# A change to a kernel

A Trainium2 kernel in raw Bass. Each change is traced through the code before it is run; then its result is given, and at the end why.

## The inputs

From the reference program:

~~~python
kernel_name = 'mk_gnn_ffn_d4_gnn_r32_06ce2b'
~~~

The reference program's inputs, by name, type and shape:

~~~text
x: float32 [3125, 256]
src: int32 [50000]
dst: int32 [50000]
edge_attr_50: float32 [50000, 50]
edge_type_8: int32 [50000]
edge_weight: float32 [50000]
node_vec: float32 [3125]
L0_gnn_weight: float32 [8, 8192]
L0_ffn_gate_w: float32 [256, 16]
L0_ffn_gate_b: float32 [16]
L0_ffn_w1: float32 [16, 256, 512]
L0_ffn_b1: float32 [16, 512]
L0_ffn_w2: float32 [16, 512, 256]
L0_ffn_b2: float32 [16, 256]
L0_ffn_gamma: float32 [256]
L0_ffn_beta: float32 [256]
L1_gnn_gat_w: float32 [256, 256]
L1_gnn_gat_a_src: float32 [4, 64]
L1_gnn_gat_a_tgt: float32 [4, 64]
L1_gnn_gat_b: float32 [256]
L1_gnn_ln_local_g: float32 [256]
L1_gnn_ln_local_b: float32 [256]
L1_gnn_ln_global_g: float32 [256]
L1_gnn_ln_global_b: float32 [256]
L1_gnn_ln2_g: float32 [256]
L1_gnn_ln2_b: float32 [256]
L1_gnn_in_proj_w: float32 [512, 256]
L1_gnn_conv_w: float32 [256, 4]
L1_gnn_conv_b: float32 [256]
L1_gnn_x_proj_w: float32 [48, 256]
L1_gnn_dt_proj_w: float32 [256, 16]
L1_gnn_dt_proj_b: float32 [256]
L1_gnn_A_log: float32 [256, 16]
L1_gnn_D_param: float32 [256]
L1_gnn_out_proj_w: float32 [256, 256]
L1_gnn_wl: float32 [256, 256]
L1_gnn_wg: float32 [256, 256]
L1_gnn_ff1_w: float32 [512, 256]
L1_gnn_ff1_b: float32 [512]
L1_gnn_ff2_w: float32 [256, 512]
L1_gnn_ff2_b: float32 [256]
L1_ffn_W_gat: float32 [256, 16]
L1_ffn_att_src: float32 [4, 4]
L1_ffn_att_dst: float32 [4, 4]
L1_ffn_b_gat: float32 [16]
L1_ffn_ln_gamma: float32 [16]
L1_ffn_ln_beta: float32 [16]
L1_ffn_W1: float32 [4, 256, 512]
L1_ffn_b1: float32 [4, 512]
L1_ffn_W2: float32 [4, 512, 256]
L1_ffn_b2: float32 [4, 256]
L1_ffn_edge_index: int32 [2, 32768]
L2_gnn_W: float32 [8, 256, 32]
L2_gnn_a: float32 [8, 64]
L2_ffn_gate_w: float32 [256, 8]
L2_ffn_gate_b: float32 [8]
L2_ffn_w1: float32 [8, 256, 1024]
L2_ffn_b1: float32 [8, 1024]
L2_ffn_w2: float32 [8, 1024, 256]
L2_ffn_b2: float32 [8, 256]
L3_gnn_mlp_w1: float32 [50, 256]
L3_gnn_mlp_b1: float32 [256]
L3_gnn_mlp_w2: float32 [256, 256]
L3_gnn_mlp_b2: float32 [256]
L3_gnn_lin1_w: float32 [256, 256]
L3_gnn_lin2_w: float32 [256, 256]
L3_gnn_lin2_b: float32 [256]
L3_gnn_lin_w: float32 [256, 256]
L3_gnn_lin_b: float32 [256]
L3_ffn_router_w1: float32 [256, 128]
L3_ffn_router_b1: float32 [128]
L3_ffn_router_w2: float32 [128, 6]
L3_ffn_router_b2: float32 [6]
L3_ffn_expert_w1: float32 [6, 256, 256]
L3_ffn_expert_b1: float32 [6, 256]
L3_ffn_expert_w2: float32 [6, 256, 256]
L3_ffn_expert_b2: float32 [6, 256]
L3_ffn_expert_w3: float32 [6, 256, 256]
L3_ffn_expert_b3: float32 [6, 256]
~~~

## The kernel

This version passes the check below. Parts that the changes do not touch are left out, as marked.

~~~python
import math
from contextlib import ExitStack
import numpy as np
import concourse.bass as bass
from concourse import mybir
ALU = mybir.AluOpType
ACT = mybir.ActivationFunctionType
AX_X = mybir.AxisListType.X
F32 = mybir.dt.float32
I32 = mybir.dt.int32
BF16 = mybir.dt.bfloat16
RMAX = bass.bass_isa.ReduceOp.max
ds = bass.ds
N, D, E = 3125, 256, 50000
# ... lines 15 to 21 left out
BLK = NGB * G
# ... lines 23 to 29 left out
def stage(k):
    return Stage(k)
# ... lines 32 to 44 left out
    def sb(self, name, shape, dt=F32):
        self.k.uid += 1
        return self.ctx.enter_context(self.nc.sbuf_tensor(f"{name}_{self.k.uid}", shape, dt))
    def ps(self, name, shape, dt=F32):
        self.k.uid += 1
        return self.ctx.enter_context(self.nc.psum_tensor(f"{name}_{self.k.uid}", shape, dt))
    def sem(self, name):
        self.k.uid += 1
        s = self.nc.alloc_semaphore(f"{name}_{self.k.uid}")
        self.sems.append(s)
        return s
# ... lines 56 to 59 left out
        self.eng, self.sem, self.n = eng, sem, 0
    def step(self, ins):
        self.n += 1
        ins.then_inc(self.sem, 1)
    def wait(self):
        self.eng.wait_ge(self.sem, self.n)
    def link(self, ins):
        self.step(ins)
        self.wait()
# ... lines 69 to 79 left out
        made, loaded = s.sem("made"), s.sem("loaded")
        with s.block() as block:
            @block.sync
            def _(sp):
                for q, name in enumerate(("dst_c", "src_c", "type_c")):
                    sp.dma_start(edge[:, q, :], a[name]).then_inc(loaded, 16)
                sp.dma_start(edge_w[:], a["weight_c"]).then_inc(loaded, 16)
                sp.dma_start(small[:], a["ffn_dst"].rearrange("(p c) -> p c", p=128)).then_inc(loaded, 16)
                for lo, hi in SPLIT:
                    sp.dma_start(k.x[lo:hi, :, :], x_rows[lo:hi, :, :]).then_inc(loaded, 16)
                sp.wait_ge(loaded, 16 * 7)
# ... lines 91 to 103 left out
        dst_f, t_of, lo, whole = (s.sb(n, [128, ECP]) for n in ("dst_f", "t_of", "lo", "whole"))
# ... lines 105 to 107 left out
        tri, before, ones = s.sb("tri", [128, 128], BF16), s.sb("before", [KC, 4, EC], BF16), s.sb("ones_b", [128, 128], BF16)
        tot, wide = s.sb("tot", [KC, NT, 4], BF16), s.sb("wide", [KC, 3, 4, 128], BF16)
        cnt, part, nb, end, base, one = (s.sb(n, [128, NT]) for n in ("cnt", "part", "nb", "end", "base", "one"))
# ... lines 111 to 115 left out
        w, row = s.sb("w_rel", [128, 2, REL, 128]), s.sb("row", [P, 3, REL, D])
        ps, ps_pos, ps_s = s.ps("ps", [P, 4, 512]), s.ps("ps_pos", [128, 2, 512]), s.ps("ps_s", [128, 512])
        made, cast, chain, hot, lows = (s.sem(n) for n in ("made", "cast", "chain", "hot", "lows"))
        tot_mm, tot_sb, cnt_mm, wide_done, pos_mm, pos_used, owned = (s.sem(n) for n in ("tot_mm", "tot_sb", "cnt_mm", "wide_done", "pos_mm", "pos_used", "owned"))
        zeroed, w_in, mm, evac, out = (s.sem(n) for n in ("zeroed", "w_in", "mm", "evac", "out"))
        stored = [s.sem(f"stored{j}") for j in range(3)]
# ... lines 122 to 264 left out
def normalise_all(k, rows, cols, eps=EPS):
# ... lines 266 to 271 left out
        ps = s.ps("turned", [128, 4, 512])
        chain, var, sd, rows_done, turned, copied = (s.sem(n) for n in ("chain", "var", "sd", "rows_done", "turned", "copied"))
# ... lines 274 to 290 left out
            def _(act):
                act.wait_ge(var, 1)
                nc.scalar.activation(veps[:], veps[:], ACT.Sqrt).then_inc(sd, 1)
                for t in range(NT):
                    act.wait_ge(turned, t + 1)
                    nc.scalar.activation(cols[:, :, t * P:(t + 1) * P],
                                         ps[:, t % 4, 0:2 * P].rearrange("p (c n) -> p c n", c=2), ACT.Copy).then_inc(copied, 1)
            @block.tensor
            def _(pe):
                for t in range(NT):
                    pe.wait_ge(rows_done, t + 1)
                    if t >= 4:
                        pe.wait_ge(copied, t - 3)
                    nc.tensor.transpose(ps[:, t % 4, 0:P], rows[:, t, 0:128], k.ident[0:P, 0:P])
                    nc.tensor.transpose(ps[:, t % 4, P:2 * P], rows[:, t, 128:256], k.ident[0:P, 0:P]).then_inc(turned, 1)
# ... lines 306 to 308 left out
    R = 3
# ... lines 310 to 415 left out
    width, row = D + heads, D + H2
    R = 4
    CH, CB = NGB // 8, BLK // 8
# ... lines 419 to 421 left out
        ps = s.ps("ps", [P, G, 512])
        msg_in = [s.sem(f"msg_in{b}") for b in range(R)]
        mm, same_done, added, ready = (s.sem(n) for n in ("mm", "same", "added", "ready"))
# ... lines 425 to 438 left out
            both = s.sb("both", [128, G, H2])
# ... lines 440 to 628 left out
            def _(dve):
                nc.vector.tensor_tensor(k.x[:], k.x[:], agg[:], ALU.add).then_inc(done, 1)
# ... lines 631 to 638 left out
def gates(k, cols, gate, n_exp, w, bias, mode, router=None, scores=None, choice=None, also=()):
# ... lines 640 to 643 left out
        lg, tmp, oh1, oh2, rest = (sb3(n) for n in ("lg", "tmp", "oh1", "oh2", "rest"))
# ... lines 645 to 647 left out
        ps = s.ps("ps", [P, 512])
        w_in, mm, ramps, chain, to_act, from_act, moved = (s.sem(n) for n in ("w_in", "mm", "ramps", "chain", "to_act", "from_act", "moved"))
# ... lines 650 to 671 left out
            def _(pool):
                nc.gpsimd.iota(ramp[:], [[0, NT], [-1, L]], base=L, channel_multiplier=0, allow_small_or_imprecise_dtypes=True).then_inc(ramps, 1)
# ... lines 674 to 765 left out
        tot, pos, part = s.sb("tot", [P, NT + 1, L]), s.sb("pos", [P, NT, L]), s.sb("part", [P, NT, L])
# ... lines 767 to 780 left out
        made, chain, summed, mm, marked, found = (s.sem(n) for n in ("made", "chain", "summed", "mm", "marked", "found"))
# ... lines 782 to 856 left out
def fetch_rows(k, table, slot_i, wt, chosen, rows, norm=None, clean=None, out=None):
# ... lines 858 to 864 left out
        used, chain, added, stored = s.sem("used"), s.sem("chain"), s.sem("added"), s.sem("stored")
# ... lines 866 to 872 left out
            mask, const = s.sb("mask", [P, 3, STEP * D], mybir.dt.uint8), s.sb("const", [P, 3])
        with s.block() as block:
            @block.gpsimd
            def _(pool):
                for n in range(NT * chosen):
                    q, t = n // STEP % chosen, n // (STEP * chosen) * STEP + n % STEP
                    if n >= RING:
                        pool.wait_ge(used, n - RING + 1)
                    nc.gpsimd.indirect_dma_start(got[:, n % RING, :], None, table, bass.IndirectOffsetOnAxis(slot_i[:, q, t:t + 1], 0)).then_inc(got_in[n % RING], 16)
# ... lines 882 to 969 left out
        rows = s.sb("rows", [P, 2, TB, D])
# ... lines 971 to 979 left out
        w_in, rows_in, stored = ([s.sem(n + "0"), s.sem(n + "1")] for n in ("w_in", "rows_in", "stored"))
        t_mm, t_ev, h_mm, h_sb, o_mm, o_done, made = (s.sem(n) for n in ("t_mm", "t_ev", "h_mm", "h_sb", "o_mm", "o_done", "made"))
# ... lines 982 to 1087 left out
def experts(k, cols, gate, acc, x):
# ... lines 1089 to 1096 left out
    with stage(k) as s:
# ... lines 1098 to 1108 left out
        zeroed, h_mm, h_sb, o_mm, o_used, chain = (s.sem(n) for n in ("zeroed", "h_mm", "h_sb", "o_mm", "o_used", "chain"))
# ... lines 1110 to 1113 left out
        with s.block() as block:
# ... lines 1115 to 1129 left out
            def _(pe):
# ... lines 1131 to 1139 left out
                with pe.Fori(0, x.n // BU) as i:
                    for b in range(BU):
                        e = i * BU + b
                        with pe.Fori(0, NB) as blk:
# ... lines 1144 to 1148 left out
                            if FM:
# ... lines 1150 to 1152 left out
                                last, n_last = mid, FM
# ... lines 1154 to 1197 left out
def finish_norm(k, v, add=None, gamma=None, beta=None, to_x=True, width=D, also=()):
    nc = k.nc
    with stage(k) as s:
# ... lines 1201 to 1204 left out
        g_in, chain, var, sd, shifted, normed, scaled, moved = (s.sem(n) for n in ("g_in", "chain", "var", "sd", "shifted", "normed", "scaled", "moved"))
# ... lines 1206 to 1217 left out
            def _(act):
                act.wait_ge(var, 1)
                nc.scalar.activation(veps[:], veps[:], ACT.Sqrt).then_inc(sd, 1)
                act.wait_ge(shifted, 1)
                for t in range(NT):
                    nc.scalar.activation(v[:, t, :], v[:, t, :], ACT.Identity, bias=shift[:, t:t + 1], scale=rstd[:, t:t + 1]).then_inc(normed, 1)
# ... lines 1224 to 1253 left out
            def _(sp):
                for lo, hi in SPLIT:
                    sp.dma_start(out[lo:hi], in_[lo:hi]).then_inc(moved, 16)
                sp.wait_ge(moved, 32)
# ... lines 1258 to 1260 left out
        ps = s.ps("turned", [128, 4, 512])
# ... lines 1262 to 1264 left out
            def _(pe):
                for t in range(NT):
                    if t >= 4:
                        pe.wait_ge(copied, t - 3)
                    nc.tensor.transpose(ps[:, t % 4, 0:P], rows[:, t, 0:128], k.ident[0:P, 0:P])
                    nc.tensor.transpose(ps[:, t % 4, P:2 * P], rows[:, t, 128:256], k.ident[0:P, 0:P]).then_inc(turned, 1)
            @block.scalar
            def _(act):
                for t in range(NT):
                    act.wait_ge(turned, t + 1)
                    nc.scalar.activation(cols[:, :, t * P:(t + 1) * P],
                                         ps[:, t % 4, 0:2 * P].rearrange("p (c n) -> p c n", c=2), ACT.Copy).then_inc(copied, 1)
def project(k, cols, w, width, rows=None, table=None, also=()):
    nc = k.nc
    with stage(k) as s:
        w_sb = s.sb("w", [128, 2, width])
        row = s.sb("row", [P, 5, width]) if rows is None else rows
        at = (lambda t: row[:, t % 5, :]) if rows is None else (lambda t: row[:, t, :])
        ps = s.ps("ps", [P, 4, 512])
        w_in, mm, evac, moved = s.sem("w_in"), s.sem("mm"), s.sem("evac"), s.sem("moved")
        stored = [s.sem(f"stored{j}") for j in range(5)]
# ... lines 1286 to 1302 left out
            def _(pe):
                pe.wait_ge(w_in, 16)
                for t in range(NT):
                    if t >= 4:
                        pe.wait_ge(evac, t - 3)
                    nc.tensor.matmul(ps[:, t % 4, 0:width], cols[:, 0, t * P:(t + 1) * P], w_sb[:, 0, :], start=True, stop=False)
                    nc.tensor.matmul(ps[:, t % 4, 0:width], cols[:, 1, t * P:(t + 1) * P], w_sb[:, 1, :], start=False, stop=True).then_inc(mm, 1)
            @block.scalar
            def _(act):
                for t in range(NT):
                    if rows is None and t >= 5:
                        act.wait_ge(stored[t % 5], 32 * (t // 5))
                    act.wait_ge(mm, t + 1)
                    nc.scalar.activation(at(t), ps[:, t % 4, 0:width], ACT.Copy).then_inc(evac, 1)
# ... lines 1317 to 1323 left out
        a_in, chain, topped, out = (s.sem(n) for n in ("a_in", "chain", "topped", "out"))
        with s.block() as block:
            @block.sync
            def _(sp):
                sp.dma_start(a_sb[:, 0, :], a_src.partition_broadcast(P)).then_inc(a_in, 16)
                sp.dma_start(a_sb[:, 1, :], a_tgt.partition_broadcast(P)).then_inc(a_in, 16)
                sp.wait_ge(topped, 1)
                with nc.allow_non_contiguous_dma(reason="a few numbers a node"):
                    sp.dma_start(src_out, s_src[:]).then_inc(out, 16)
                sp.wait_ge(out, 16)
            @block.gpsimd
            def _(pool):
                pool.wait_ge(topped, 1)
                nc.gpsimd.partition_all_reduce(top_all[:], top[:], P, RMAX)
# ... lines 1338 to 1348 left out
def divide(k, agg, out, heads, eps, add=None, bias=None, width=D):
    nc = k.nc
    HD = width // heads
    with stage(k) as s:
        den, none = s.sb("den", [P, NT, heads]), s.sb("none", [P, NT, heads])
        b_sb = s.sb("bias", [P, width])
        low = s.sb("low", [P, NT, width]) if add is not None else None
        b_in, chain, lows, exps = (s.sem(n) for n in ("b_in", "chain", "lows", "exps"))
        with s.block() as block:
            @block.sync
            def _(sp):
                if bias is not None:
                    sp.dma_start(b_sb[:], bias.partition_broadcast(P)).then_inc(b_in, 16)
# ... lines 1362 to 1386 left out
            def _(act):
                if add is not None:
                    act.wait_ge(lows, 1)
                    nc.scalar.activation(low[:], low[:], ACT.Exp).then_inc(exps, 1)
def sort_nodes(k, rank_i, noise, also=()):
    nc = k.nc
    with stage(k) as s:
        before = s.sb("before", [P, P])
# ... lines 1395 to 1397 left out
        parts = s.sb("parts", [P, 3, NT])
        rank = s.sb("rank", [P, NT])
        in_, made, chain, keyed, out, back, moved = (s.sem(n) for n in ("in", "made", "chain", "keyed", "out", "back", "moved"))
        with s.block() as block:
# ... lines 1402 to 1415 left out
            def _(pool):
                nc.gpsimd.memset(before[:], 1.0).then_inc(made, 1)
                pool.wait_ge(made, 1)
                nc.gpsimd.affine_select(out=before[:], in_=before[:], compare_op=ALU.is_gt, fill=0.0, base=0,
                                        pattern=[[-1, P]], channel_multiplier=1).then_inc(made, 1)
            @block.vector
            def _(dve):
# ... lines 1423 to 1425 left out
                dve.sem_inc(keyed, 1)
# ... lines 1427 to 1439 left out
def permute(k, rows, dram, rank_i, scatter, also=()):
    nc = k.nc
    with stage(k) as s:
        moved, other = s.sem("moved"), s.sem("other")
        with s.block() as block:
            @block.sync
            def _(sp):
                for dst, src in also:
                    for lo, hi in SPLIT:
                        sp.dma_start(dst[lo:hi], src[lo:hi]).then_inc(other, 16)
                if also:
                    sp.wait_ge(other, 32 * len(also))
            @block.gpsimd
            def _(pool):
                for t in range(NT):
                    at = bass.IndirectOffsetOnAxis(rank_i[:, t:t + 1], 0)
                    if scatter:
                        nc.gpsimd.indirect_dma_start(dram, at, rows[:, t, :], None).then_inc(moved, 16)
                    else:
                        nc.gpsimd.indirect_dma_start(rows[:, t, :], None, dram, at).then_inc(moved, 16)
# ... lines 1460 to 1466 stand in the diff
    BLK = [(n0, min(500, N - n0)) for n0 in range(0, N, 500)]
    NBK = len(BLK)
    with stage(k) as s:
        w = s.sb("w", [128, 2, 2 * D])
        cw, cb = s.sb("cw", [128, 2, KW]), s.sb("cb", [128, 2])
        xp = s.sb("xp", [128, 2, N + KW - 1])
        wx = s.sb("wx", [128, 2, DT_ROW + DT_RANK])
        ps = s.ps("ps", [128, 4, 512])
        ps_d = s.ps("ps_d", [DT_ROW + DT_RANK, 2, 512])
        loaded, mm, evac, chain, convd, acted, dmm, dev = (s.sem(n) for n in ("loaded", "mm", "evac", "chain", "convd", "acted", "dmm", "dev"))
        with s.block() as block:
            @block.sync
            def _(sp):
                sp.dma_start(w[:], w_in.rearrange("(c p) f -> p c f", p=128)).then_inc(loaded, 16)
                sp.dma_start(cw[:], conv_w.rearrange("(c p) f -> p c f", p=128)).then_inc(loaded, 16)
# ... lines 1482 to 1493 stand in the diff
                        if n >= 4:
                            pe.wait_ge(evac, n - 3)
                        for c in range(2):
                            ins = nc.tensor.matmul(ps[:, n % 4, 0:m], w[:, c, o * 128:(o + 1) * 128], cols[:, c, n0:n0 + m], start=c == 0, stop=c == 1)
                        ins.then_inc(mm, 1)
                        n += 1
                pe.wait_ge(acted, 2)
                for q, (n0, m) in enumerate(BLK):
# ... lines 1502 to 1507 left out
            def _(act):
                n = 0
                for o in range(4):
                    for n0, m in BLK:
                        act.wait_ge(mm, n + 1)
                        if o < 2:
                            ins = nc.scalar.activation(xp[:, o, KW - 1 + n0:KW - 1 + n0 + m], ps[:, n % 4, 0:m], ACT.Copy)
                        else:
                            ins = nc.scalar.activation(z[:, o - 2, n0:n0 + m], ps[:, n % 4, 0:m], ACT.Silu)
                        ins.then_inc(evac, 1)
                        n += 1
                for c in range(2):
                    act.wait_ge(convd, c + 1)
                    nc.scalar.activation(xc[:, c, :], xc[:, c, :], ACT.Silu, bias=cb[:, c:c + 1]).then_inc(acted, 1)
                for q, (n0, m) in enumerate(BLK):
                    act.wait_ge(dmm, q + 1)
                    nc.scalar.activation(dbc[:, n0:n0 + m], ps_d[:, q % 2, 0:m], ACT.Copy).then_inc(dev, 1)
            @block.vector
# ... lines 1526 to 1532 stand in the diff
                    for q in range(1, KW):
                        ins = nc.vector.scalar_tensor_tensor(xc[:, h, :], xp[:, h, q:q + N], cw[:, h, q:q + 1], xc[:, h, :], ALU.mult, ALU.add)
# ... lines 1535 to 1713 stand in the diff
        w = s.sb("w", [128, 4, D])
        g = s.sb("g", [P, 2, D])
        ps = s.ps("ps", [P, 2, 512])
        w_in, mm, gated, chain = (s.sem(n) for n in ("w_in", "mm", "gated", "chain"))
        with s.block() as block:
            @block.sync
            def _(sp):
                sp.dma_start(w[:, 0:2, :], wa.rearrange("(c p) f -> p c f", p=128)).then_inc(w_in, 16)
                sp.dma_start(w[:, 2:4, :], wb.rearrange("(c p) f -> p c f", p=128)).then_inc(w_in, 16)
            @block.tensor
            def _(pe):
                pe.wait_ge(w_in, 32)
                for t in range(NT):
# ... lines 1727 to 1731 left out
                    ins.then_inc(mm, 1)
            @block.scalar
            def _(act):
                for t in range(NT):
                    if t >= 2:
                        act.wait_ge(chain, 3 * (t - 1))
                    act.wait_ge(mm, t + 1)
                    nc.scalar.activation(g[:, t % 2, :], ps[:, t % 2, 0:D], ACT.Sigmoid).then_inc(gated, 1)
            @block.vector
            def _(dve):
                c = Chain(dve, chain)
                for t in range(NT):
                    c.link(nc.vector.tensor_tensor(a_rows[:, t, :], a_rows[:, t, :], b_rows[:, t, :], ALU.subtract))
                    dve.wait_ge(gated, t + 1)
                    c.link(nc.vector.tensor_tensor(a_rows[:, t, :], a_rows[:, t, :], g[:, t % 2, :], ALU.mult))
                    c.link(nc.vector.tensor_tensor(a_rows[:, t, :], a_rows[:, t, :], b_rows[:, t, :], ALU.add))
def small_edge_sums(k, table, tgt, top, agg, src_c, dst_c):
# ... lines 1749 to 1752 left out
    with stage(k) as s:
        idx, dsti = s.sb("idx", [Q, GT + G], I32), s.sb("dsti", [Q, GT + G], I32)
        dstf, tile_of, lo = s.sb("dstf", [Q, GT]), s.sb("tile_of", [Q, GT]), s.sb("lo", [Q, GT])
# ... lines 1756 to 1764 left out
        row_in = [s.sem("row_in0"), s.sem("row_in1")]
# ... lines 1766 to 1771 left out
        ps = s.ps("ps", [P, 512])
        loaded, made, chain, idx_done, mm, e_done, a_done, ready = (s.sem(n) for n in ("loaded", "made", "chain", "idx", "mm", "e_done", "a_done", "ready"))
        turns, own_e, own_a, scaled = s.sem("turns"), s.sem("own_e"), s.sem("own_a"), s.sem("scaled")
        msg_in = [s.sem("msg_in0"), s.sem("msg_in1")]
        LG = GT // G
        with s.block() as block:
# ... lines 1778 to 1835 left out
            def _(dve):
# ... lines 1837 to 1848 left out
                base = c.n
# ... lines 1850 to 1910 left out
        chain = s.sem("chain")
        with s.block() as block:
            @block.vector
            def _(dve):
                c = Chain(dve, chain)
                c.link(nc.vector.tensor_reduce(total[:], v.rearrange("p t (h e) -> p t e h", e=4), AX_X, ALU.add))
                c.link(nc.vector.tensor_scalar(score[:], total[:], 0.25, None, ALU.mult))
def gat_scores(k, rows, heads, a_src, a_tgt, src_out, vt):
# ... lines 1919 to 1921 left out
    with stage(k) as s:
# ... lines 1923 to 1927 left out
        a_in, chain, topped, spread, lowered, raised, out = (s.sem(n) for n in ("a_in", "chain", "topped", "spread", "lowered", "raised", "out"))
# ... lines 1929 to 1939 left out
            def _(pool):
                pool.wait_ge(topped, 1)
                nc.gpsimd.partition_all_reduce(top_all[:], top[:], P, RMAX).then_inc(spread, 1)
            @block.scalar
            def _(act):
                act.wait_ge(lowered, 1)
                nc.scalar.activation(u[:, :, 0:heads], s_src[:], ACT.Exp).then_inc(raised, 1)
                nc.scalar.activation(u[:, :, heads:H2], s_src[:], ACT.Exp, scale=0.2).then_inc(raised, 1)
                act.wait_ge(lowered, 2)
                nc.scalar.activation(vt[:], vt[:], ACT.Exp)
# ... lines 1950 to 1970 left out
        chain, red, sines = s.sem("chain"), s.sem("red"), s.sem("sines")
# ... lines 1972 to 1983 left out
            def _(act):
                act.wait_ge(red, 1)
                nc.scalar.activation(cut[:], q[:], ACT.Sin, scale=math.pi / 20).then_inc(sines, 1)
def add_bias(k, rows, bias, softplus=False, to_x=False):
    nc = k.nc
    with stage(k) as s:
        b_sb = s.sb("bias", [P, D])
        soft = s.sb("soft", [P, NT, D]) if softplus else None
        b_in, chain, biased, done = (s.sem(n) for n in ("b_in", "chain", "biased", "done"))
        with s.block() as block:
            @block.sync
            def _(sp):
                sp.dma_start(b_sb[:], bias.partition_broadcast(P)).then_inc(b_in, 16)
# ... lines 1997 to 2009 left out
            def _(act):
                if softplus:
                    act.wait_ge(biased, 1)
                    nc.scalar.activation(soft[:], rows[:], ACT.Abs).then_inc(done, 1)
                    act.wait_ge(done, 1)
                    nc.scalar.activation(soft[:], soft[:], ACT.Exp, scale=-1.0).then_inc(done, 1)
                    act.wait_ge(done, 2)
                    nc.scalar.activation(soft[:], soft[:], ACT.Ln, bias=1.0).then_inc(done, 1)
# ... lines 2018 to 2022 left out
            def _(dve):
                k.nc.vector.memset(gate[:], 1.0).then_inc(done, 1)
def routed(k, rows, n_exp, chosen, x, gate_w, gate_b, mode, capacity=None, norm=None, clean=None, out=None, **more):
# ... lines 2026 to 2029 left out
    with tensor("wt", [P, chosen, NT]) as wt, tensor("slot_i", [P, chosen, NT], I32) as slot_i, \
            tensor("token_i", [P, 2 * blocks + 2], I32) as token_i, tensor("block_i", [1, blocks], I32) as block_i:
        with tensor("oh", [P, chosen, NT, n_exp]) as oh:
            with nc.sbuf_tensor(f"cols_{x.f}_{n_exp}", [128, 2, N], F32) as cols:
# ... lines 2034 to 2038 left out
def build(nc, a, out, layers=8):
# ... lines 2040 to 2042 left out
    with ctx:
        keep = lambda name, shape, dt=F32: ctx.enter_context(nc.sbuf_tensor(name, shape, dt))
        sbt = lambda name, shape=(P, NT, D), dt=F32: nc.sbuf_tensor(name, list(shape), dt)
# ... lines 2046 to 2051 left out
        k.ident, k.ones = keep("ident", [128, 128]), keep("ones", [128, 128])
        k.rec = nc.dram_tensor("rec", [SLOTS, RW], F32, kind="Internal").ap()
        k.rel_rows = nc.dram_tensor("rel_rows", [N, REL * D], F32, kind="Internal").ap()
        dram = lambda n, w: nc.dram_tensor(n, [N, w], F32, kind="Internal").ap()
        d = {n: dram("d_" + n, w) for n, w in (("xn", D), ("local", D), ("sorted", D), ("gat4", D + 8), ("gat8", D + 16), ("small", 20), ("lin1", D))}
        tiles = lambda n: d[n].rearrange("(t p) f -> p t f", p=P)
        most = (most_blocks(2, 16) + 1) * BR
# ... lines 2059 to 2064 stand in the diff
        k.ffn_lo_r = nc.dram_tensor("ffn_lo_r", [32768], F32, kind="Internal").ap()
        x_rows = a["x"].rearrange("(t p) f -> p t f", p=P)
        out_rows = out.rearrange("(t p) f -> p t f", p=P)
        k.degree = keep("degree", [P, NT])
        with nc.sbuf_tensor("src_rel", [128, BLK], I32) as src_rel, nc.sbuf_tensor("ramp_r", [128, P], F32) as ramp_r:
            with nc.sbuf_tensor("fld", [128, ECP, 4], F32) as fld, nc.sbuf_tensor("slot_i0", [128, EC], I32) as slot_i, nc.sbuf_tensor("pad_i0", [128, 2, NT], I32) as pad_i:
                with nc.sbuf_tensor("cols_a", [128, 2, N], F32) as cols, nc.sbuf_tensor("edge", [128, 3, ECP], I32) as edge, \
                        nc.sbuf_tensor("edge_w0", [128, ECP], F32) as edge_w, nc.sbuf_tensor("small0", [128, 256], I32) as small:
                    load_all(k, a, x_rows, edge, edge_w, small, ramp_r)
                    with sbt("rows_a") as rows:
# ... lines 2075 to 2082 left out
        if layers >= 3:
# ... lines 2084 to 2089 left out
            with sbt("rank_i", [P, NT], I32) as rank_i:
                with sbt("agg_c", [P, NT, D + 4]) as agg, sbt("rows_d") as rows, sbt("local_d") as local:
                    edge_sums(k, d["gat4"], k.src_i, agg, heads=4, vt=vt4)
                    transfer(k, rows[:], tiles("xn"))
                    divide(k, agg, local, 4, 1e-16, add=rows, bias=a["L1_gnn_gat_b"])
                    finish_norm(k, local, None, a["L1_gnn_ln_local_g"], a["L1_gnn_ln_local_b"], to_x=False)
                    sort_nodes(k, rank_i, a["node_vec"], also=[(tiles("local"), local[:])])
                    permute(k, rows, d["sorted"], rank_i, scatter=True)
                with sbt("xc", [128, 2, N]) as xc, sbt("z", [128, 2, N]) as z, sbt("dbc", [DT_ROW + DT_RANK, N]) as dbc:
                    with sbt("cols_e", [128, 2, N]) as cols:
                        with sbt("rows_e") as rows:
# ... lines 2101 to 2109 stand in the diff
                        permute(k, y, d["sorted"], rank_i, scatter=False, also=[(rows[:], tiles("xn")), (local[:], tiles("local"))])
                        finish_norm(k, y, rows, a["L1_gnn_ln_global_g"], a["L1_gnn_ln_global_b"], to_x=False)
                        with sbt("cols_f", [128, 2, N]) as la, sbt("cols_g", [128, 2, N]) as ya:
                            turn_all(k, local, la)
                            turn_all(k, y, ya)
                            mix(k, local, y, la, ya, a["wl"], a["wg"])
                    with sbt("ff_g") as ff, sbt("gate_g", [P, NT, 1]) as gate, sbt("cols_h", [128, 2, N]) as cols:
                        turn_all(k, local, cols)
                        ones_gate(k, gate)
                        experts(k, cols, gate, ff, Experts(1, 512, ACT.Relu, a["ff1_w"], a["ff1_b"], a["ff2_w"], a["L1_gnn_ff2_b"]))
# ... lines 2120 to 2206 left out
~~~

## The check

Each version is built for the chip and then run in the instruction-level simulator with its race detector on. The run must end, and the outputs must be finite and agree with the reference within bounds. A version can fail by a data race, a semaphore race, a deadlock, NaN or inf, wrong values, a read of memory that it has not written, or a refusal by the build. The simulator fills memory that was never written with NaN and refuses most reads of bytes that still belong to an earlier tile.

## Change 1, to the kernel above

~~~diff
--- before.py
+++ after.py
@@ -1460,7 +1460,7 @@
                 pool.wait_ge(moved, 16 * NT)
 STATES, DT_RANK = 16, 16
 BC = 2 * STATES
-DT_ROW = 3 * BC
+DT_ROW = BC
 def mamba_inputs(k, cols, xc, z, dbc, w_in, conv_w, conv_b, x_proj):
     nc = k.nc
     KW = 4
@@ -1482,12 +1482,11 @@
                 with nc.allow_non_contiguous_dma(reason="one number a channel"):
                     sp.dma_start(cb[:], conv_b.rearrange("(c p) -> p c", p=128)).then_inc(loaded, 16)
                 xw = x_proj.rearrange("(c p) f -> p c f", p=128)
-                for part in range(3):
-                    sp.dma_start(wx[:, :, part * BC:(part + 1) * BC], xw[:, :, DT_RANK:DT_RANK + BC]).then_inc(loaded, 16)
+                sp.dma_start(wx[:, :, 0:BC], xw[:, :, DT_RANK:DT_RANK + BC]).then_inc(loaded, 16)
                 sp.dma_start(wx[:, :, DT_ROW:DT_ROW + DT_RANK], xw[:, :, 0:DT_RANK]).then_inc(loaded, 16)
             @block.tensor
             def _(pe):
-                pe.wait_ge(loaded, 112)
+                pe.wait_ge(loaded, 80)
                 n = 0
                 for o in range(4):
                     for n0, m in BLK:
@@ -1526,7 +1525,7 @@
             def _(dve):
                 c = Chain(dve, chain)
                 c.link(nc.vector.memset(xp[:, :, 0:KW - 1], 0.0))
-                dve.wait_ge(loaded, 112)
+                dve.wait_ge(loaded, 80)
                 for h in range(2):
                     dve.wait_ge(evac, (h + 1) * NBK)
                     c.link(nc.vector.tensor_scalar(xc[:, h, :], xp[:, h, 0:N], cw[:, h, 0:1], None, ALU.mult))
@@ -1535,179 +1534,182 @@
                         if q < KW - 1:
                             c.link(ins)
                     ins.then_inc(convd, 1)
-def scan_steps(k, xc, dbc, dt, u, parts, dt_w, dt_b, d_param):
-    nc = k.nc
-    BLK = [(n0, min(500, N - n0)) for n0 in range(0, N, 500)]
-    NBK = len(BLK)
-    with stage(k) as s:
-        r, poly = s.sb("r", [128, N]), s.sb("poly", [128, N])
-        w_dt, dtb, dp = s.sb("w_dt", [DT_ROW + DT_RANK, D]), s.sb("dtb", [128, 2]), s.sb("dp", [128, 2])
-        part, rest = s.sb("part", [DT_ROW, N], mybir.dt.bfloat16), s.sb("rest", [DT_ROW, N])
+def scan_steps(k, xc, dbc, dt, u, dt_w, dt_b):
+    nc = k.nc
+    CUTS = [(n0, min(n0 + 500, N)) for n0 in range(0, N, 500)]
+    HALF = [(0, 1500), (1500, N)]
+    UNITS = [(h, lo, hi) for h in range(2) for lo, hi in HALF]
+    chunks = lambda i: [c for c in CUTS if UNITS[i][1] <= c[0] < UNITS[i][2]]
+    before = lambda i: sum(len(chunks(j)) for j in range(i))
+    SERIES = (0.14005997, 0.14000902, 0.20010764, 0.33333208)
+    with stage(k) as s:
+        w_dt, dtb = s.sb("w_dt", [DT_ROW + DT_RANK, D]), s.sb("dtb", [128, 2])
+        two, r, poly = s.sb("two", [128, 1]), s.sb("r", [128, 2, N - 1500]), s.sb("poly", [128, N - 1500])
         ps = s.ps("ps", [128, 4, 512])
-        two = s.sb("two", [128, 1])
-        loaded, made, mm, dts, chain, exps, parted, rests, r_free, u_done = (
-            s.sem(n) for n in ("loaded", "made", "mm", "dts", "chain", "exps", "parted", "rests", "r_free", "u_done"))
+        loaded, made, mm, evac, exps, ready, r_free, chain, stored = (
+            s.sem(n) for n in ("loaded", "made", "mm", "evac", "exps", "ready", "r_free", "chain", "stored"))
         with s.block() as block:
             @block.sync
             def _(sp):
+                sp.dma_start(k.bc_d.rearrange("v s n -> (v s) n"), dbc[0:BC, :]).then_inc(stored, 16)
                 sp.wait_ge(made, 1)
                 sp.dma_start(w_dt[DT_ROW:DT_ROW + DT_RANK, :], dt_w).then_inc(loaded, 16)
                 with nc.allow_non_contiguous_dma(reason="one number a channel"):
                     sp.dma_start(dtb[:], dt_b.rearrange("(c p) -> p c", p=128)).then_inc(loaded, 16)
-                    sp.dma_start(dp[:], d_param.rearrange("(c p) -> p c", p=128)).then_inc(loaded, 16)
+                sp.wait_ge(stored, 16)
             @block.gpsimd
             def _(pool):
                 nc.gpsimd.memset(w_dt[:], 0.0).then_inc(made, 1)
                 nc.gpsimd.memset(two[:], 2.0).then_inc(made, 1)
-                pool.wait_ge(parted, 1)
-                nc.gpsimd.tensor_tensor(rest[:], dbc[0:DT_ROW, :], part[:], ALU.subtract).then_inc(rests, 1)
-                pool.wait_ge(parted, 3)
-                nc.gpsimd.tensor_tensor(rest[:], rest[:], part[:], ALU.subtract).then_inc(rests, 1)
             @block.tensor
             def _(pe):
-                pe.wait_ge(loaded, 48)
-                for h in range(2):
-                    for q, (n0, m) in enumerate(BLK):
-                        n = h * NBK + q
+                pe.wait_ge(loaded, 32)
+                n = 0
+                for i, (h, _, _) in enumerate(UNITS):
+                    for lo, hi in chunks(i):
                         if n >= 4:
-                            pe.wait_ge(dts, n - 3)
-                        nc.tensor.matmul(ps[:, n % 4, 0:m], w_dt[:, h * 128:(h + 1) * 128], dbc[:, n0:n0 + m], start=True, stop=True).then_inc(mm, 1)
+                            pe.wait_ge(evac, n - 3)
+                        nc.tensor.matmul(ps[:, n % 4, 0:hi - lo], w_dt[:, h * 128:(h + 1) * 128], dbc[:, lo:hi], start=True, stop=True).then_inc(mm, 1)
+                        n += 1
             @block.scalar
             def _(act):
-                act.wait_ge(loaded, 48)
-                for h in range(2):
-                    for q, (n0, m) in enumerate(BLK):
-                        n = h * NBK + q
+                act.wait_ge(loaded, 32)
+                act.wait_ge(made, 2)
+                for i, (h, lo, hi) in enumerate(UNITS):
+                    for q, (a, b) in enumerate(chunks(i)):
+                        n = before(i) + q
                         act.wait_ge(mm, n + 1)
-                        nc.scalar.activation(dt[:, h, n0:n0 + m], ps[:, n % 4, 0:m], ACT.Identity, bias=dtb[:, h:h + 1]).then_inc(dts, 1)
-                    act.wait_ge(dts, (h + 1) * NBK)
-                    nc.scalar.activation(u[:, h, :], dt[:, h, :], ACT.Abs).then_inc(exps, 1)
-                    act.wait_ge(exps, 4 * h + 1)
-                    nc.scalar.activation(dt[:, h, :], dt[:, h, :], ACT.Relu).then_inc(exps, 1)
-                    nc.scalar.activation(u[:, h, :], u[:, h, :], ACT.Exp, scale=-1.0).then_inc(exps, 1)
-                    act.wait_ge(exps, 4 * h + 3)
-                    if h == 0:
-                        act.wait_ge(made, 2)
-                    else:
-                        act.wait_ge(r_free, 1)
-                    nc.scalar.activation(r[:], u[:, h, :], ACT.Identity, bias=two[:]).then_inc(exps, 1)
-                nc.scalar.activation(part[:], dbc[0:DT_ROW, :], ACT.Copy).then_inc(parted, 1)
-                act.wait_ge(parted, 1)
-                nc.scalar.activation(parts[0:BC, :], part[0:BC, :], ACT.Copy).then_inc(parted, 1)
-                act.wait_ge(rests, 1)
-                act.wait_ge(parted, 2)
-                nc.scalar.activation(part[:], rest[:], ACT.Copy).then_inc(parted, 1)
-                act.wait_ge(parted, 3)
-                nc.scalar.activation(parts[BC:2 * BC, :], part[BC:2 * BC, :], ACT.Copy)
-                act.wait_ge(rests, 2)
-                nc.scalar.activation(parts[2 * BC:3 * BC, :], rest[2 * BC:3 * BC, :], ACT.Copy)
-                for h in range(2):
-                    act.wait_ge(u_done, h + 1)
-                    nc.scalar.activation(xc[:, h, :], xc[:, h, :], ACT.Identity, scale=dp[:, h:h + 1])
+                        nc.scalar.activation(u[:, h, a:b], ps[:, n % 4, 0:b - a], ACT.Abs, bias=dtb[:, h:h + 1])
+                        nc.scalar.activation(dt[:, h, a:b], ps[:, n % 4, 0:b - a], ACT.Relu, bias=dtb[:, h:h + 1]).then_inc(evac, 1)
+                    act.wait_ge(evac, before(i + 1))
+                    nc.scalar.activation(u[:, h, lo:hi], u[:, h, lo:hi], ACT.Exp, scale=-1.0).then_inc(exps, 1)
+                    act.wait_ge(exps, i + 1)
+                    if i >= 2:
+                        act.wait_ge(r_free, i - 1)
+                    nc.scalar.activation(r[:, i % 2, 0:hi - lo], u[:, h, lo:hi], ACT.Identity, bias=two[:]).then_inc(ready, 1)
             @block.vector
             def _(dve):
                 c = Chain(dve, chain)
-                for h in range(2):
-                    dth, uh = dt[:, h, :], u[:, h, :]
-                    dve.wait_ge(exps, 4 * h + 4)
-                    c.link(nc.vector.reciprocal(r[:], r[:]))
-                    c.link(nc.vector.tensor_tensor(r[:], r[:], uh, ALU.mult))
-                    c.link(nc.vector.tensor_tensor(uh, r[:], r[:], ALU.mult))
-                    c.link(nc.vector.tensor_scalar(poly[:], uh, 1.0 / 15, None, ALU.mult))
-                    for odd in (13, 11, 9, 7, 5, 3):
-                        c.link(nc.vector.scalar_tensor_tensor(poly[:], poly[:], 1.0 / odd, uh, ALU.add, ALU.mult))
-                    c.link(nc.vector.scalar_tensor_tensor(poly[:], poly[:], 1.0, r[:], ALU.add, ALU.mult))
+                for i, (h, lo, hi) in enumerate(UNITS):
+                    dth, uh, ri, p = dt[:, h, lo:hi], u[:, h, lo:hi], r[:, i % 2, 0:hi - lo], poly[:, 0:hi - lo]
+                    dve.wait_ge(ready, i + 1)
+                    c.link(nc.vector.reciprocal(ri, ri))
+                    c.link(nc.vector.tensor_tensor(ri, ri, uh, ALU.mult))
+                    c.link(nc.vector.tensor_tensor(uh, ri, ri, ALU.mult))
+                    c.link(nc.vector.tensor_scalar(p, uh, SERIES[0], None, ALU.mult))
+                    for coef in SERIES[1:]:
+                        c.link(nc.vector.scalar_tensor_tensor(p, p, coef, uh, ALU.add, ALU.mult))
+                    c.link(nc.vector.scalar_tensor_tensor(p, p, 1.0, ri, ALU.add, ALU.mult))
                     dve.sem_inc(r_free, 1)
-                    c.link(nc.vector.scalar_tensor_tensor(dth, poly[:], 2.0, dth, ALU.mult, ALU.add))
-                    nc.vector.tensor_tensor(uh, dth, xc[:, h, :], ALU.mult).then_inc(u_done, 1)
-def selective_scan(k, y, z, parts, dt, u, a_log):
-    nc = k.nc
-    SN, CH, NC = STATES, 625, 5
-    CUT = [(0, 512), (512, CH - 512)]
-    with stage(k) as s:
-        al, A = s.sb("al", [128, 2, SN]), s.sb("A", [128, 2, SN + 1])
-        a_s = s.sb("a_s", [128, 2, 2])
-        sel, mask = s.sb("sel", [DT_ROW, 2, 2, 128], mybir.dt.bfloat16), s.sb("mask", [DT_ROW, BC + 1])
-        dA, dB, hh = (s.sb(n, [128, 2, 2, CH]) for n in ("dA", "dB", "hh"))
-        ps = s.ps("ps", [128, 2, 2, 1024])
-        loaded, chain, exps, prods, adds, sels, bcs = (s.sem(n) for n in ("loaded", "chain", "exps", "prods", "adds", "sels", "bcs"))
+                    c.link(nc.vector.scalar_tensor_tensor(dth, p, 2.0, dth, ALU.mult, ALU.add))
+                    c.step(nc.vector.tensor_tensor(uh, dth, xc[:, h, lo:hi], ALU.mult))
+def selective_scan(k, xc, z, dt, u, a_log, d_param):
+    nc = k.nc
+    SN, CH, R = STATES, 447, 4
+    CUTS = [(lo, min(lo + CH, N)) for lo in range(0, N, CH)]
+    STEPS = len(CUTS) * SN
+    with stage(k) as s:
+        al, A, dp = s.sb("al", [128, 2, SN]), s.sb("A", [128, 2, SN]), s.sb("dp", [128, 2])
+        rows = s.sb("rows", [128, R, 2, CH])
+        dB, hh, pr = s.sb("dB", [128, 3, 2, CH]), s.sb("hh", [128, 2, 2, CH]), s.sb("pr", [128, 2, 2, CH])
+        carry = s.sb("carry", [128, SN, 2])
+        dA, row_c, ps_y = s.ps("dA", [128, 2, 2, 512]), s.ps("row_c", [128, 2, 512]), s.ps("ps_y", [128, 2, 512])
+        loaded, raised, negated, exps, carried, ins_done, c_done, scanned, prods, y_mm, y_read = (
+            s.sem(n) for n in ("loaded", "raised", "negated", "exps", "carried", "ins", "c_done", "scanned", "prods", "y_mm", "y_read"))
+        row_in = [s.sem(f"row_in{b}") for b in range(R)]
+        cut = lambda n: CUTS[n // SN]
+        size = lambda n: cut(n)[1] - cut(n)[0]
+        both = lambda row, m: row.unsqueeze(1).to_broadcast([128, 2, m])
         with s.block() as block:
             @block.sync
             def _(sp):
                 sp.dma_start(al[:], a_log.rearrange("(c p) n -> p c n", p=128)).then_inc(loaded, 16)
+                with nc.allow_non_contiguous_dma(reason="one number a channel"):
+                    sp.dma_start(dp[:], d_param.rearrange("(c p) -> p c", p=128)).then_inc(loaded, 16)
+                for n in range(STEPS):
+                    if n >= R:
+                        sp.wait_ge(ins_done, n - R + 1)
+                        sp.wait_ge(c_done, n - R + 1)
+                    lo, hi = cut(n)
+                    sp.dma_start(rows[:, n % R, :, 0:hi - lo], k.bc_d[:, n % SN, lo:hi].partition_broadcast(128)).then_inc(row_in[n % R], 16)
             @block.gpsimd
             def _(pool):
-                pool.sem_inc(adds, 2)
-                with pool.Fori(0, SN // 2) as i:
-                    for q in range(2 * NC):
-                        n, b, c = i * (2 * NC) + q, q % 2, q % NC
-                        pool.wait_ge(prods, n + 3)
-                        ycut = y[:, :, c * CH:(c + 1) * CH]
-                        nc.gpsimd.tensor_tensor(ycut, ycut, dA[:, b, :, :], ALU.add).then_inc(adds, 1)
+                for n in range(STEPS):
+                    lo, hi = cut(n)
+                    pool.wait_ge(row_in[n % R], 16 * (n // R + 1))
+                    if n >= 3:
+                        pool.wait_ge(scanned, n - 2)
+                    nc.gpsimd.tensor_tensor(dB[:, n % 3, :, 0:hi - lo], both(rows[:, n % R, 0, 0:hi - lo], hi - lo), u[:, :, lo:hi], ALU.mult).then_inc(ins_done, 1)
             @block.tensor
             def _(pe):
-                pe.sem_inc(bcs, 2)
-                with pe.Fori(0, SN // 2) as i:
-                    for q in range(2 * NC):
-                        n, b, c = i * (2 * NC) + q, q % 2, q % NC
-                        pe.wait_ge(sels, i * 2 + q // NC + 1)
-                        pe.wait_ge(prods, n + 1)
-                        for v in range(2):
-                            for lo, m in CUT:
-                                ins = nc.tensor.matmul(ps[:, b, v, lo:lo + m], sel[:, q // NC, v, :], parts[:, c * CH + lo:c * CH + lo + m], start=True, stop=True)
-                        ins.then_inc(bcs, 1)
+                for n in range(STEPS):
+                    st, c = n % SN, n // SN
+                    pe.wait_ge(prods, n + 1)
+                    if st == 0 and c:
+                        pe.wait_ge(y_read, c)
+                    for h in range(2):
+                        ins = nc.tensor.matmul(ps_y[:, h, 0:size(n)], k.ident[:], pr[:, n % 2, h, 0:size(n)], start=st == 0, stop=st == SN - 1)
+                    ins.then_inc(y_mm, 1)
             @block.scalar
             def _(act):
-                act.wait_ge(loaded, 16)
-                nc.scalar.activation(A[:, :, 0:SN], al[:], ACT.Exp).then_inc(exps, 1)
-                with act.Fori(0, SN // 2) as i:
-                    for q in range(2 * NC):
-                        n, b, c = i * (2 * NC) + q, q % 2, q % NC
-                        act.wait_ge(sels, i * 2 + q // NC + 1)
-                        act.wait_ge(adds, n + 1)
-                        for h in range(2):
-                            nc.scalar.activation(dA[:, b, h, :], dt[:, h, c * CH:(c + 1) * CH], ACT.Exp, scale=a_s[:, q // NC, h:h + 1]).then_inc(exps, 1)
-            @block.vector
-            def _(dve):
-                c_ = Chain(dve, chain)
-                dve.wait_ge(exps, 1)
-                c_.step(nc.vector.memset(A[:, :, SN:SN + 1], 0.0))
-                c_.link(nc.vector.tensor_scalar(A[:, :, 0:SN], A[:, :, 0:SN], -1.0, None, ALU.mult))
-                c_.link(nc.vector.tensor_tensor(mask[:], k.ident[0:DT_ROW, 0:BC + 1], k.ident[0:DT_ROW, BC:2 * BC + 1], ALU.add))
-                c_.link(nc.vector.tensor_tensor(mask[:], mask[:], k.ident[0:DT_ROW, 2 * BC:3 * BC + 1], ALU.add))
-                dve.sem_inc(prods, 2)
-                def state(st, v):
-                    nc.vector.tensor_copy(a_s[:, v, :], A[:, :, ds(st, 1)].rearrange("p c a -> p (c a)"))
-                    nc.vector.tensor_copy(sel[:, v, 0, :], mask[:, ds(st, 1)].to_broadcast([DT_ROW, 128]))
-                    nc.vector.tensor_copy(sel[:, v, 1, :], mask[:, ds(SN + st, 1)].to_broadcast([DT_ROW, 128])).then_inc(sels, 1)
-                def both(row):
-                    return row.unsqueeze(1).to_broadcast([128, 2, CH])
-                state(0, 0)
-                def inputs(b, n, c):
-                    dve.wait_ge(bcs, n + 3)
-                    nc.vector.tensor_tensor(dB[:, b, :, :], both(ps[:, b, 0, 0:CH]), u[:, :, c * CH:(c + 1) * CH], ALU.mult).then_inc(chain, 1)
-                def two_states(i, last):
-                    for q in range(2 * NC):
-                        n, b, c = i * (2 * NC) + q, q % 2, q % NC
-                        if c == 2:
-                            state(i * 2 + q // NC + 1, 1 - q // NC)
-                        dve.wait_ge(chain, base + 3 * n + 1)
-                        dve.wait_ge(exps, 2 * n + 3)
-                        for h in range(2):
-                            nc.vector.tensor_tensor_scan(hh[:, b, h, :], dA[:, b, h, :], dB[:, b, h, :], 0.0 if c == 0 else hh[:, 1 - b, h, CH - 1:CH],
-                                                         ALU.mult, ALU.add).then_inc(chain, 1)
-                        if not last or q < 2 * NC - 1:
-                            inputs(1 - b, n + 1, (q + 1) % NC)
-                        dve.wait_ge(chain, base + 3 * n + 3)
-                        nc.vector.tensor_tensor(dA[:, b, :, :], both(ps[:, b, 1, 0:CH]), hh[:, b, :, :], ALU.mult).then_inc(prods, 1)
-                base = c_.n
-                inputs(0, 0, 0)
-                with dve.Fori(0, SN // 2 - 1) as i:
-                    two_states(i, False)
-                two_states(SN // 2 - 1, True)
-                c_.n = base + 3 * SN * NC
-                dve.wait_ge(adds, SN * NC + 2)
-                c_.link(nc.vector.tensor_tensor(z[:], y[:], z[:], ALU.mult))
+                def decays(n):
+                    lo, hi = cut(n)
+                    for h in range(2):
+                        ins = nc.scalar.activation(dA[:, n % 2, h, 0:hi - lo], dt[:, h, lo:hi], ACT.Exp, scale=A[:, h, n % SN:n % SN + 1])
+                    ins.then_inc(exps, 1)
+                def outputs(n):
+                    act.wait_ge(row_in[n % R], 16 * (n // R + 1))
+                    nc.scalar.activation(row_c[:, n % 2, 0:size(n)], rows[:, n % R, 1, 0:size(n)], ACT.Copy).then_inc(c_done, 1)
+                act.wait_ge(loaded, 32)
+                nc.scalar.activation(A[:], al[:], ACT.Exp).then_inc(raised, 1)
+                act.wait_ge(negated, 1)
+                for n in range(2):
+                    decays(n)
+                    outputs(n)
+                for n in range(STEPS):
+                    act.wait_ge(scanned, n + 1)
+                    nc.scalar.activation(carry[:, n % SN, :], hh[:, n % 2, :, size(n) - 1], ACT.Copy).then_inc(carried, 1)
+                    if n + 2 < STEPS:
+                        decays(n + 2)
+                        act.wait_ge(prods, n + 1)
+                        outputs(n + 2)
+            @block.vector
+            def _(dve):
+                dve.wait_ge(raised, 1)
+                nc.vector.tensor_scalar(A[:], A[:], -1.0, None, ALU.mult).then_inc(negated, 1)
+                def scan(n):
+                    st, m = n % SN, size(n)
+                    dve.wait_ge(exps, n + 1)
+                    dve.wait_ge(ins_done, n + 1)
+                    if n >= 2:
+                        dve.wait_ge(carried, n - 1)
+                        dve.wait_ge(prods, n - 1)
+                    for h in range(2):
+                        ins = nc.vector.tensor_tensor_scan(hh[:, n % 2, h, 0:m], dA[:, n % 2, h, 0:m], dB[:, n % 3, h, 0:m], carry[:, st, h:h + 1] if n >= SN else 0.0, ALU.mult, ALU.add)
+                    ins.then_inc(scanned, 1)
+                def product(n):
+                    m = size(n)
+                    dve.wait_ge(c_done, n + 1)
+                    if n >= 2:
+                        dve.wait_ge(y_mm, n - 1)
+                    dve.wait_ge(scanned, n + 1)
+                    nc.vector.tensor_tensor(pr[:, n % 2, :, 0:m], both(row_c[:, n % 2, 0:m], m), hh[:, n % 2, :, 0:m], ALU.mult).then_inc(prods, 1)
+                def finish(c):
+                    lo, hi = CUTS[c]
+                    dve.wait_ge(y_mm, SN * (c + 1))
+                    for h in range(2):
+                        ins = nc.vector.scalar_tensor_tensor(xc[:, h, lo:hi], xc[:, h, lo:hi], dp[:, h:h + 1], ps_y[:, h, 0:hi - lo], ALU.mult, ALU.add)
+                    ins.then_inc(y_read, 1)
+                    dve.wait_ge(y_read, c + 1)
+                    nc.vector.tensor_tensor(z[:, :, lo:hi], xc[:, :, lo:hi], z[:, :, lo:hi], ALU.mult)
+                scan(0)
+                for n in range(STEPS):
+                    if n + 1 < STEPS:
+                        scan(n + 1)
+                    if n % SN == 0 and n:
+                        finish(n // SN - 1)
+                    product(n)
+                finish(len(CUTS) - 1)
 def mix(k, a_rows, b_rows, a_cols, b_cols, wa, wb):
     nc = k.nc
     with stage(k) as s:
@@ -2059,6 +2061,7 @@
         k.answered = nc.dram_tensor("answered", [most, D], F32, kind="Internal").ap()
         k.tokens = nc.dram_tensor("tokens", [N, D], F32, kind="Internal").ap()
         k.keys_d = nc.dram_tensor("keys_d", [N], F32, kind="Internal").ap()
+        k.bc_d = nc.dram_tensor("bc_d", [2, STATES, N], F32, kind="Internal").ap()
         k.w_rel = a["w_rel"]
         k.lo_r = nc.dram_tensor("lo_r", [SLOTS], F32, kind="Internal").ap()
         k.tile_d = nc.dram_tensor("tile_d", [BLK], I32, kind="Internal").ap()
@@ -2101,9 +2104,9 @@
                             transfer(k, rows[:], tiles("sorted"))
                             turn_all(k, rows, cols)
                         mamba_inputs(k, cols, xc, z, dbc, a["in_proj_w"], a["L1_gnn_conv_w"], a["L1_gnn_conv_b"], a["x_proj_w"])
-                    with sbt("dt", [128, 2, N]) as dt, sbt("u", [128, 2, N]) as u, sbt("parts", [DT_ROW, N], mybir.dt.bfloat16) as parts:
-                        scan_steps(k, xc, dbc, dt, u, parts, a["dt_proj_w"], a["L1_gnn_dt_proj_b"], a["L1_gnn_D_param"])
-                        selective_scan(k, xc, z, parts, dt, u, a["L1_gnn_A_log"])
+                    with sbt("dt", [128, 2, N]) as dt, sbt("u", [128, 2, N]) as u:
+                        scan_steps(k, xc, dbc, dt, u, a["dt_proj_w"], a["L1_gnn_dt_proj_b"])
+                        selective_scan(k, xc, z, dt, u, a["L1_gnn_A_log"], a["L1_gnn_D_param"])
                     project(k, z, a["out_proj_w"], D, table=d["sorted"])
                 with sbt("local_f") as local:
                     with sbt("y_f") as y, sbt("rows_f") as rows:
~~~

### Trace

1. Hunks in order.
- `DT_ROW` goes from 96 to 32, so `wx` is [128,2,48], `ps_d` [48,2,512], `dbc` [48,N] and `w_dt` [48,256].
- `mamba_inputs` has one B/C load in place of three, and its `loaded` waits go from 112 to 80.
- `scan_steps` drops `part`, `rest`, `parts` and `dp`. It works in four units, with `r` in two slots and new semaphores `evac`, `ready` and `stored`, and it stores `dbc[0:BC]` to `k.bc_d`.
- `selective_scan` is rewritten: time cuts of 447, rings `rows` (4), `dB` (3), `hh`, `pr`, `dA` and `row_c` (2), an accumulator `ps_y`, and `carry`.
- `build` adds `k.bc_d` and changes the two calls.

2. `mamba_inputs` counts. The DMAs on `loaded` are w, cw, cb, the B/C part and the dt part: 5 × 16 = 80, equal to both waits. Columns 0:32 of `wx` take `xw` columns 16:48 and columns 32:48 take 0:16, so all 48 are written. The projection matmul lines are left out. The evacuation writes all 48 rows of `dbc` from `ps_d`.

3. `scan_steps`, DRAM store. `k.bc_d.rearrange("v s n -> (v s) n")` is [32,3125], and so is the source. Row 0 is B state 0 and row 16 is C state 0, so v=0 is B and v=1 is C. Is the store finished before it is read? `sp.wait_ge(stored, 16)` is the full count of the only DMA on `stored`, and the readers sit in the next stage.

4. `scan_steps`, PE and ScalarE. `CUTS` has 7 pieces, the last 3000..3125. `chunks` gives 3, 4, 3, 4 and `before` gives 0, 3, 7, 10, 14. At n=4 PE waits `evac` >= 1. That increment sits on the Relu, the second reader of bank 0, and the ScalarE queue is strict FIFO, so Abs of that bank is done too. At n=13 the wait is 10, which covers chunk 9 in the same bank. Rows 0:32 of `w_dt` are zeros, so K=48 only adds zeros. The sync queue waits for the memset through `made` before it loads rows 32:48. `loaded` is 2 × 16 = 32.

5. Is `u` read by Exp before the Abs writes land? `act.wait_ge(evac, before(i + 1))` comes first: 3 for unit 0 and 14 for unit 3. The next read of `u` waits `exps` >= i+1. `r[:, i % 2]` is rewritten at i=2 after `r_free` >= 1, which DVE raises after the linked last read of `ri` in unit 0. At i=3 it needs 2. The largest slice is 1625, the width of `r` and `poly`.

6. DVE in `scan_steps`. Every dependent pair has a `link` between. The closing `c.step` writes `uh`, and the next unit touches another slice of `u`. Its first link waits for the total including that step, so the chain count stays exact. `dth` was written by Relu, which precedes `ready` through the `evac` wait.

7. Is the shortened series accurate? With t = u/(u+2) <= 1/3, x = t² <= 1/9. At x = 1/9 the fit gives 0.33333208 + (0.20010764 + (0.14000902 + 0.0155622)/9)/9 = 0.357487. The true sum 1/3 + x/5 + x²/7 + x³/9 + ... is about 0.357487. At x near 0 the constant is off by about 1e-6. The values hold.

8. Memory. PSUM in `selective_scan` is `dA` 4 banks, `row_c` 2 and `ps_y` 2: exactly 8. SBUF there is rows 14304, dB 10728, hh 7152, pr 7152 and small ones, near 39.8 KB. The old `scan_steps` held r 12500, poly 12500, part 6250, rest 12500, w_dt 1024 and parts 6250, near 51 KB, beside the same large tiles. The peak does not grow.

9. `rows` ring. CUTS is seven pieces, the last 2682..3125 (443), so STEPS = 112. DMA n=4 waits `ins_done` >= 1 and `c_done` >= 1, the two readers of slot 0. n=111 waits for 108 of each. `row_in[0]` reaches 16 for n=0 and 32 for n=4. The second DMA is issued only after both consumers passed their wait for 16, so two transfers never share a semaphore in flight.

10. Pool. `dB[:, n % 3]` at n=3 waits `scanned` >= 1, which means scan 0 is done. At n=111 it waits 109, covering scan 108. Both operands and the output are SBUF, which GpSimd needs.

11. `dA` and `row_c`. `decays(n+2)` follows `scanned` >= n+1, so the reader of that slot is finished; meanwhile DVE may scan n+1 in the other two banks. `outputs(n+2)` follows `prods` >= n+1, so product n has left bank n%2. No ScalarE write meets a DVE read in one bank. `A` is ordered by `raised` and then `negated`.

12. `hh` and `carry`. Scan n overwrites slot n%2 after `carried` >= n-1 and `prods` >= n-1, both readers of scan n-2. Scan 16 reads `carry[:, 0]` with `carried` >= 15; copy 0 is covered. Copy 16 rewrites it only after `scanned` >= 17. For n < 16 the initial value is 0.0, so nothing unwritten is read. The last column index is `size(n) - 1`: 446, or 442 in the last cut.

13. Product and PE. Product n waits `c_done`, `scanned` n+1 and `y_mm` >= n-1, so matmul n-2 has read that `pr` slot. PE waits `prods` >= n+1. The `ps_y` halves are separate banks, each with one group: start at st 0, stop at st 15. The Trainium skill's PSUM page says `first_mm` clears only its own bank's bits, so the two interleaved groups do not disturb each other.

14. `finish`. At n=16 DVE runs scan 17, then waits `y_mm` >= 16. Product 15 was issued in the previous trip, so PE can reach it. PE at n=16 waits `y_read` >= 1 before it restarts the banks. The final call waits 112, after product 111. `xc` is read back only after `y_read` >= c+1. `dp` comes before `raised`, which follows `loaded` >= 32.

15. Can the five queues lock? Scan n+1 needs decays n+1 and copy n-1, both from ScalarE trip n-1 after `scanned` >= n and before its wait on `prods`. Product n needs outputs n, which comes in trip n-2 after product n-2. DMA n needs only steps up to n-4. Each edge points back to earlier work. At n=110 and 111 ScalarE only copies carries.

16. Operand rules. Scan takes `dA` from PSUM and `dB` from SBUF. The product takes `row_c` from PSUM and `hh` from SBUF. `finish` takes `ps_y` from PSUM and `xc` from SBUF. Each has one PSUM tensor, as the PSUM page of the Trainium skill requires, and PSUM writes are fp32. Matmul width is 447 <= 512. The broadcast source [2,447] fits the destination [128,2,447].

17. Result. y = sum C·h + D·x, then times z, matches the old arithmetic, which added the products onto `xc` scaled by D and multiplied by z. No fault was found. The riskiest access is the rewrite of `dA` in PSUM while DVE scans, closed by `act.wait_ge(scanned, n + 1)`; next is the restart of `ps_y`, closed by `pe.wait_ge(y_read, c)`. What remains open is the builder's handling of the two-dimensional `partition_broadcast`, which the printed lines do not show. The forecast is a pass.

Verdict before the run: it passes the check (chance of passing: 87 in 100).

### Result

The version passed the check.

## Why change 1 passed

A near version failed with a data race:

~~~text
PsumBankConflict: PSUM bank conflict (core 0): Activation READ(ps_367) and the earlier DVE READ(ps_367) both use PSUM bank 0, partitions 0-31, and nothing orders them: the earlier instruction is DVE instruction #3293 and engine Activation is only synchronized with DVE instructions through #3292.
[cut]
~~~

From that version to this one (the hunks that bear on the fault; 6 others are left out):

~~~diff
--- before.py
+++ after.py
@@ -1553,62 +1557,52 @@
                 with nc.allow_non_contiguous_dma(reason="one number a channel"):
                     sp.dma_start(dtb[:], dt_b.rearrange("(c p) -> p c", p=128)).then_inc(loaded, 16)
-                    sp.dma_start(dp[:], d_param.rearrange("(c p) -> p c", p=128)).then_inc(loaded, 16)
                 sp.wait_ge(stored, 16)
             @block.gpsimd
             def _(pool):
                 nc.gpsimd.memset(w_dt[:], 0.0).then_inc(made, 1)
+                nc.gpsimd.memset(two[:], 2.0).then_inc(made, 1)
             @block.tensor
             def _(pe):
-                pe.wait_ge(loaded, 48)
-                for h in range(2):
-                    for q, (lo, hi) in enumerate(CUTS):
-                        n = h * NBK + q
+                pe.wait_ge(loaded, 32)
+                n = 0
+                for i, (h, _, _) in enumerate(UNITS):
+                    for lo, hi in chunks(i):
                         if n >= 4:
-                            pe.wait_ge(absolute, n - 3)
-                            pe.wait_ge(positive, n - 3)
+                            pe.wait_ge(evac, n - 3)
                         nc.tensor.matmul(ps[:, n % 4, 0:hi - lo], w_dt[:, h * 128:(h + 1) * 128], dbc[:, lo:hi], start=True, stop=True).then_inc(mm, 1)
+                        n += 1
             @block.scalar
             def _(act):
-                def magnitude(n):
-                    h, (lo, hi) = n // NBK, CUTS[n % NBK]
-                    act.wait_ge(mm, n + 1)
-                    if n >= 2:
-                        act.wait_ge(summed, n - 1)
-                    nc.scalar.activation(soft[:, n % 2, 0:hi - lo], ps[:, n % 4, 0:hi - lo], ACT.Abs, bias=dtb[:, h:h + 1]).then_inc(absolute, 1)
-                nc.scalar.preload_act_table_set("natural_log_exp_and_others")
-                act.wait_ge(loaded, 48)
-                magnitude(0)
-                for n in range(2 * NBK):
-                    h, (lo, hi) = n // NBK, CUTS[n % NBK]
-                    at = soft[:, n % 2, 0:hi - lo]
-                    if n + 1 < 2 * NBK:
-                        magnitude(n + 1)
-                    act.wait_ge(absolute, n + 1)
-                    nc.scalar.activation(at, at, ACT.Exp, scale=-1.0).then_inc(exped, 1)
-                    act.wait_ge(exped, n + 1)
-                    nc.scalar.activation(at, at, ACT.Ln, bias=1.0).then_inc(logged, 1)
-                for h in range(2):
-                    act.wait_ge(u_done, (h + 1) * NBK)
-                    nc.scalar.activation(xc[:, h, :], xc[:, h, :], ACT.Identity, scale=dp[:, h:h + 1]).then_inc(scaled, 1)
-            @block.vector
-            def _(dve):
-                dve.wait_ge(loaded, 48)
-                def positives(n):
-                    h, (lo, hi) = n // NBK, CUTS[n % NBK]
-                    dve.wait_ge(mm, n + 1)
-                    if n >= 2:
-                        dve.wait_ge(summed, n - 1)
-                    nc.vector.tensor_scalar(raised[:, n % 2, 0:hi - lo], ps[:, n % 4, 0:hi - lo], dtb[:, h:h + 1], 0.0, ALU.add, ALU.max).then_inc(positive, 1)
-                positives(0)
-                for n in range(2 * NBK):
-                    h, (lo, hi) = n // NBK, CUTS[n % NBK]
-                    if n + 1 < 2 * NBK:
-                        positives(n + 1)
-                    dve.wait_ge(logged, n + 1)
-                    dve.wait_ge(positive, n + 1)
-                    nc.vector.tensor_tensor(dt[:, h, lo:hi], raised[:, n % 2, 0:hi - lo], soft[:, n % 2, 0:hi - lo], ALU.add).then_inc(summed, 1)
-                    dve.wait_ge(summed, n + 1)
-                    nc.vector.tensor_tensor(u[:, h, lo:hi], dt[:, h, lo:hi], xc[:, h, lo:hi], ALU.mult).then_inc(u_done, 1)
-def selective_scan(k, y, z, dt, u, a_log):
+                act.wait_ge(loaded, 32)
+                act.wait_ge(made, 2)
+                for i, (h, lo, hi) in enumerate(UNITS):
+                    for q, (a, b) in enumerate(chunks(i)):
+                        n = before(i) + q
+                        act.wait_ge(mm, n + 1)
+                        nc.scalar.activation(u[:, h, a:b], ps[:, n % 4, 0:b - a], ACT.Abs, bias=dtb[:, h:h + 1])
+                        nc.scalar.activation(dt[:, h, a:b], ps[:, n % 4, 0:b - a], ACT.Relu, bias=dtb[:, h:h + 1]).then_inc(evac, 1)
+                    act.wait_ge(evac, before(i + 1))
+                    nc.scalar.activation(u[:, h, lo:hi], u[:, h, lo:hi], ACT.Exp, scale=-1.0).then_inc(exps, 1)
+                    act.wait_ge(exps, i + 1)
+                    if i >= 2:
+                        act.wait_ge(r_free, i - 1)
+                    nc.scalar.activation(r[:, i % 2, 0:hi - lo], u[:, h, lo:hi], ACT.Identity, bias=two[:]).then_inc(ready, 1)
+            @block.vector
+            def _(dve):
+                c = Chain(dve, chain)
+                for i, (h, lo, hi) in enumerate(UNITS):
+                    dth, uh, ri, p = dt[:, h, lo:hi], u[:, h, lo:hi], r[:, i % 2, 0:hi - lo], poly[:, 0:hi - lo]
+                    dve.wait_ge(ready, i + 1)
+                    c.link(nc.vector.reciprocal(ri, ri))
+                    c.link(nc.vector.tensor_tensor(ri, ri, uh, ALU.mult))
+                    c.link(nc.vector.tensor_tensor(uh, ri, ri, ALU.mult))
+                    c.link(nc.vector.tensor_scalar(p, uh, SERIES[0], None, ALU.mult))
+                    for coef in SERIES[1:]:
+                        c.link(nc.vector.scalar_tensor_tensor(p, p, coef, uh, ALU.add, ALU.mult))
+                    c.link(nc.vector.scalar_tensor_tensor(p, p, 1.0, ri, ALU.add, ALU.mult))
+                    dve.sem_inc(r_free, 1)
+                    c.link(nc.vector.scalar_tensor_tensor(dth, p, 2.0, dth, ALU.mult, ALU.add))
+                    c.step(nc.vector.tensor_tensor(uh, dth, xc[:, h, lo:hi], ALU.mult))
+def selective_scan(k, xc, z, dt, u, a_log, d_param):
     nc = k.nc
     SN, CH, R = STATES, 447, 4
~~~

In `scan_steps` each chunk of `ps` needs two readings, one for the magnitude and one for the positive part. Both now sit on ScalarE: `ACT.Abs` into `u`, then `ACT.Relu` into `dt` with `.then_inc(evac, 1)`. The two reads of a bank are on one engine, and the rule is between two engines, so they do not conflict. `pe.wait_ge(evac, n - 3)` keeps the next matmul out until both are done. DVE never touches `ps`; it starts at `dve.wait_ge(ready, i + 1)` on SBUF data.

The near version had `magnitude(n)` on ScalarE and `positives(n)` on DVE. Both read `ps[:, n % 4, ...]` after the same `mm` >= n + 1, with no wait between them. The message names an Activation read and a DVE read of one PSUM tensor in bank 0; likely they are `magnitude(0)` and `positives(0)`. Its PE waits on `absolute` and `positive` ordered only the next writer.

The deciding rule is in the message and in the Trainium skill's PSUM page: two engines may not use one bank and quadrant at once, two reads included. That page measured ScalarE and VectorE reads together as an error with mostly wrong data; this near version on a chip is not run.

The later pair `dA` and `row_c` is kept apart by `act.wait_ge(scanned, n + 1)` and `act.wait_ge(prods, n + 1)`.

The trace in hindsight. The forecast was right. Step 4 decided it: it names Relu as "the second reader of bank 0" behind Abs on one FIFO queue, which is what the near version lacked, though it argues this for PE's reuse of the bank rather than for two engines reading together. Step 11 closes the same kind of risk for `dA` and `row_c`.

Recounted: 80 on `loaded`, `before` at 0, 3, 7, 10, 14, STEPS 112, waits of 108 and 109 at n=111, and 0.357487 at x = 1/9.

Step 2 left the projection matmul open because its lines are left out, and step 17 left open the builder's handling of `partition_broadcast` on a [2,447] source. The pass settles both for the simulator.

To carry over. When elementwise work on a matmul result is split over or merged from ScalarE and VectorE, list every reader of each PSUM bank and quadrant and check that they sit on one engine or that a wait orders them; a shared wait on the matmul orders neither reader against the other, and two reads by two engines already conflict.
